# A change to a kernel

A Trainium2 kernel in Tile for eight cores. Each change is traced through the code before it is run; then its result is given, and at the end why.

## The inputs

From the reference program:

~~~python
kernel_name = 'mk_seq_preln_d1_jaxref_r4_49629d'
~~~

The reference program's inputs, by name, type and shape, before any split over the cores:

~~~text
L0_attn_x: bfloat16 [16, 512, 256]
L0_attn_wq: bfloat16 [256, 256]
L0_attn_bq: bfloat16 [256]
L0_attn_wk: bfloat16 [256, 256]
L0_attn_bk: bfloat16 [256]
L0_attn_wv: bfloat16 [256, 256]
L0_attn_bv: bfloat16 [256]
L0_attn_wbeta: bfloat16 [256, 16]
L0_attn_bbeta: bfloat16 [16]
L0_attn_wo: bfloat16 [256, 256]
L0_attn_bo: bfloat16 [256]
L0_attn_w1: bfloat16 [256, 1024]
L0_attn_b1: bfloat16 [1024]
L0_attn_w2: bfloat16 [1024, 256]
L0_attn_b2: bfloat16 [256]
L0_attn_ln1_scale: bfloat16 [256]
L0_attn_ln2_scale: bfloat16 [256]
L0_ffn_weight: bfloat16 [256, 256]
L0_ffn_disha: bfloat16 [64, 256]
~~~

## The kernel

This version passes the check below.

~~~python
import numpy as np
import ml_dtypes
import concourse.bass as bass
import concourse.tile as tile
from concourse import mybir
from concourse.kernels.custom_comms import mesh
BF = mybir.dt.bfloat16
F32 = mybir.dt.float32
I32 = mybir.dt.int32
AF = mybir.ActivationFunctionType
OP = mybir.AluOpType
AX = mybir.AxisListType
P = 128
MAGIC = float(0x5F3759DF)
LAG = 12.0
def input_shard_spec():
    return {"L0_attn_x": (("core_a", "core_b", "hbm"), None, None)}
def _consts():
    p = np.arange(P)
    c = np.zeros((P, 672), np.float32)
    c[:, 0:128] = np.eye(P)
    c[0, 128:256] = 1.0
    t = np.arange(32)
    c[:, 256:288] = (p[:, None] % 32 <= t[None, :]).astype(np.float32)
    c[:, 288:416] = (p[:, None] // 16 == p[None, :] // 16).astype(np.float32)
    tt = np.arange(16)
    c[:, 416:672] = -(tt[None, :] <= tt[:, None]).astype(np.float32).reshape(1, 256)
    f = np.zeros((P, 2), np.float32)
    f[:, 0] = (p % 32 < 16).astype(np.float32)
    f[:, 1] = (p % 32 >= 16).astype(np.float32)
    return c.astype(ml_dtypes.bfloat16), f
def kernel(tc, ins, outs):
    nc = tc.nc
    out = outs[0]
    x = ins["L0_attn_x"]
    g = {k[3:]: v for k, v in ins.items()}
    cb, cf = _consts()
    cb_d = nc.inline_tensor(cb)
    cf_d = nc.inline_tensor(cf)
    U4, H = 4, 16
    NS = U4 * H
    from contextlib import ExitStack
    with ExitStack() as es:
        W = es.enter_context(tc.tile_pool(name="w", bufs=1))
        S = es.enter_context(tc.tile_pool(name="s", bufs=2))
        S1 = es.enter_context(tc.tile_pool(name="s1", bufs=1))
        S4 = es.enter_context(tc.tile_pool(name="s4", bufs=4))
        PB = es.enter_context(tc.tile_pool(name="pb", bufs=7, space=bass.MemoryType.PSUM))
        PZ = es.enter_context(tc.tile_pool(name="pz", bufs=1, space=bass.MemoryType.PSUM))
        def bank(dt=F32):
            n = 512 if dt == F32 else 1024
            return PB.tile([P, n], dt, name="bank", tag="bank")
        xs = []
        for s in range(2):
            xt = W.tile([P, U4, 256], BF, name=f"x{s}")
            for b in range(2):
                (nc.sync if b == 0 else nc.scalar).dma_start(out=xt[:, 2 * b:2 * b + 2, :], in_=x[b, 256 * s:256 * s + 256].rearrange("(i p) d -> p i d", p=P))
            xs.append(xt)
            if s == 0:
                cst = W.tile([P, 672], BF, name="cst")
                nc.sync.dma_start(out=cst[:], in_=cb_d[:])
                wraw = W.tile([P, 2, 784], BF, name="wraw")
                lnb = W.tile([P, 14], BF, name="lnb")
                nc.scalar.dma_start(out=lnb[:, 0:2], in_=g["attn_ln1_scale"].rearrange("(k p) -> p k", p=P))
                for nm, o, n in (("attn_wq", 0, 256), ("attn_wk", 256, 256), ("attn_wv", 512, 256), ("attn_wbeta", 768, 16)):
                    nc.sync.dma_start(out=wraw[:, :, o:o + n], in_=g[nm].rearrange("(k p) n -> p k n", p=P))
        ident = cst[:, 0:128]
        onesrow = cst[:, 128:256]
        cmask = cst[:, 256:288]
        dmask = cst[:, 288:416]
        tmask = cst[:, 416:672]
        brow = W.tile([P, 528], BF, name="brow")
        brow2 = W.tile([P, 512], BF, name="brow2")
        nc.vector.memset(brow[:].bitcast(F32), 0.0)
        nc.gpsimd.memset(brow2[:], 0.0)
        for nm, o, n in (("attn_bk", 0, 256), ("attn_bv", 256, 256), ("attn_bbeta", 512, 16)):
            nc.scalar.dma_start(out=brow[0:1, o:o + n], in_=g[nm].rearrange("(o n) -> o n", o=1))
        nc.scalar.dma_start(out=lnb[:, 12:14], in_=g["attn_bq"].rearrange("(k p) -> p k", p=P))
        csf = W.tile([P, 2], F32, name="csf")
        nc.scalar.dma_start(out=csf[:], in_=cf_d[:])
        nc.scalar.dma_start(out=lnb[:, 2:4], in_=g["attn_ln2_scale"].rearrange("(k p) -> p k", p=P))
        nc.scalar.dma_start(out=lnb[:, 4:12], in_=g["attn_b1"].rearrange("(m p) -> p m", p=P))
        for nm, o in (("attn_bo", 0), ("attn_b2", 256)):
            nc.scalar.dma_start(out=brow2[0:1, o:o + 256], in_=g[nm].rearrange("(o n) -> o n", o=1))
        wo = W.tile([P, 2, 256], BF, name="wo")
        nc.sync.dma_start(out=wo[:], in_=g["attn_wo"].rearrange("(k p) n -> p k n", p=P))
        w1 = W.tile([P, 2, 1024], BF, name="w1")
        nc.sync.dma_start(out=w1[:], in_=g["attn_w1"].rearrange("(k p) n -> p k n", p=P))
        w2 = W.tile([P, 8, 256], BF, name="w2")
        nc.sync.dma_start(out=w2[:], in_=g["attn_w2"].rearrange("(k p) n -> p k n", p=P))
        wf = W.tile([P, 2, 256], BF, name="wf")
        nc.sync.dma_start(out=wf[:], in_=g["ffn_weight"].rearrange("(k p) n -> p k n", p=P))
        dsh = W.tile([P, 256], BF, name="dsh")
        nc.sync.dma_start(out=dsh[0:64, :], in_=g["ffn_disha"][:, :])
        nc.sync.dma_start(out=dsh[64:128, :], in_=g["ffn_disha"][:, :])
        lnf = W.tile([P, 14], F32, name="lnf")
        nc.vector.tensor_copy(out=lnf[:, 0:2], in_=lnb[:, 0:2])
        wqkv = W.tile([P, 2, 784], BF, name="wqkv")
        perm = lambda t_, o: t_[:, o:o + 16]
        for k in range(2):
            nc.vector.tensor_scalar(out=wqkv[:, k, 0:768], in0=wraw[:, k, 0:768], scalar1=lnf[:, k:k + 1], scalar2=None, op0=OP.mult)
            nc.vector.tensor_scalar(out=wqkv[:, k, 768:784].rearrange("p (j g q) -> p g j q", j=4, g=2), in0=wraw[:, k, 768:784].rearrange("p (g j q) -> p g j q", g=2, j=4), scalar1=lnf[:, k:k + 1], scalar2=None, op0=OP.mult)
        bbs = W.tile([P, 16], BF, name="bbs")
        nc.vector.tensor_copy(out=bbs[:].rearrange("p (j g q) -> p g j q", j=4, g=2), in_=brow[:, 512:528].rearrange("p (g j q) -> p g j q", g=2, j=4))
        nc.vector.tensor_copy(out=lnf[:, 2:14], in_=lnb[:, 2:14])
        Tbd = W.tile([P, NS, 128], BF, name="Tbd")
        Gbd = W.tile([P, NS, 128], BF, name="Gbd")
        Pbs = [W.tile([P, NS, 128], BF, name=f"Pb{s}") for s in range(2)]
        for t_ in (Gbd, Tbd, Pbs[0], Pbs[1]):
            nc.gpsimd.memset(t_[:].rearrange("p n t -> p (n t)").bitcast(F32), 0.0)
        def rsqrt(xin, n, tag, iters=2):
            y = S.tile([P, n], F32, name="rs_y" + tag)
            t = S.tile([P, n], F32, name="rs_t" + tag)
            nc.vector.tensor_scalar(out=y[:].bitcast(I32), in0=xin.bitcast(I32), scalar1=-0.5, scalar2=MAGIC, op0=OP.mult, op1=OP.add)
            for _ in range(iters):
                nc.vector.tensor_tensor(out=t[:], in0=xin, in1=y[:], op=OP.mult)
                nc.vector.scalar_tensor_tensor(out=t[:], in0=t[:], scalar=-0.5, in1=y[:], op0=OP.mult, op1=OP.mult)
                nc.vector.scalar_tensor_tensor(out=y[:], in0=t[:], scalar=1.5, in1=y[:], op0=OP.add, op1=OP.mult)
            return y
        state = {}
        pz = PZ.tile([P, 64], F32, name="pz")
        def front(s):
            mv = S.tile([P, U4, 2], F32, name="mv")
            for u in range(U4):
                st = S4.tile([P, 6], F32, name="st")
                nc.vector.bn_stats(out=st[:], in_=xs[s][:, u, :])
                nc.vector.bn_aggr(out=mv[:, u, :], in_=st[:])
            ve = S.tile([P, 2, U4], F32, name="ve")
            nc.vector.tensor_scalar(out=ve[:, 0, :], in0=mv[:, :, 1], scalar1=1e-5, scalar2=None, op0=OP.add)
            nc.vector.tensor_scalar(out=ve[:, 1, :], in0=mv[:, :, 1], scalar1=1.0 + 1e-6, scalar2=1e-11, op0=OP.mult, op1=OP.add)
            rs2 = rsqrt(ve[:].rearrange("p a u -> p (a u)"), 2 * U4, "a")
            rstd, rc = rs2[:, 0:U4], rs2[:, U4:2 * U4]
            x1 = W.tile([P, U4, 256], BF, name=f"x1_{s}")
            h = S1.tile([P, U4, 256], BF, name="h")
            for u in range(U4):
                nc.vector.tensor_scalar(out=h[:, u, :], in0=xs[s][:, u, :], scalar1=mv[:, u, 0:1], scalar2=rc[:, u:u + 1], op0=OP.subtract, op1=OP.mult)
                nc.gpsimd.tensor_scalar(out=x1[:, u, :], in0=xs[s][:, u, :], scalar1=mv[:, u, 0:1], scalar2=rstd[:, u:u + 1], op0=OP.subtract, op1=OP.mult)
            yield 1.5
            hT = S1.tile([P, 2, 512], BF, name="hT")
            for k in range(2):
                pt = bank(BF)
                for u in range(U4):
                    nc.tensor.transpose(pt[:, u * 128:(u + 1) * 128], h[:, u, k * 128:(k + 1) * 128], ident)
                nc.scalar.copy(out=hT[:, k, :], in_=pt[:, 0:512])
            yield 2
            KV = W.tile([P, U4, 2, 256], BF, name=f"KV{s}")
            ss = S.tile([P, U4, H], F32, name="ss")
            for u in range(U4):
                p1 = bank()
                for k in range(2):
                    nc.tensor.matmul(p1[:], lhsT=hT[:, k, u * 128:(u + 1) * 128], rhs=wqkv[:, k, 256:768], start=(k == 0), stop=False)
                nc.tensor.matmul(p1[:], lhsT=onesrow, rhs=brow[:, 0:512], start=False, stop=True)
                nc.scalar.copy(out=KV[:, u, :, :].rearrange("p a e -> p (a e)"), in_=p1[:])
                ksq = S.tile([P, 256], BF, name="ksq")
                nc.scalar.activation(out=ksq[:], in_=p1[:, 0:256], func=AF.Square)
                nc.vector.tensor_reduce(out=ss[:, u, :], in_=ksq[:].rearrange("p (h e) -> p h e", e=16), axis=AX.X, op=OP.add)
            yield 4
            pbt = bank()
            for u in range(U4):
                sl = slice(u * 16, u * 16 + 16)
                for k in range(2):
                    nc.tensor.matmul(pbt[:, sl], lhsT=hT[:, k, u * 128:(u + 1) * 128], rhs=wqkv[:, k, 768:784], start=(k == 0), stop=False)
                nc.tensor.matmul(pbt[:, sl], lhsT=onesrow, rhs=bbs[:], start=False, stop=True)
            bt = S.tile([P, NS], F32, name="bt")
            nc.scalar.activation(out=bt[:], in_=pbt[:, 0:64], func=AF.Tanh, scale=0.5)
            beta = S.tile([P, NS], BF, name="beta")
            nc.vector.tensor_scalar(out=beta[:], in0=bt[:], scalar1=0.5, scalar2=0.5, op0=OP.mult, op1=OP.add)
            ssf = ss[:].rearrange("p u h -> p (u h)")
            yk = rsqrt(ssf, NS, "k")
            nk = S.tile([P, U4, H], F32, name="nk")
            nkf = nk[:].rearrange("p u h -> p (u h)")
            nc.vector.tensor_tensor(out=nkf, in0=ssf, in1=yk[:], op=OP.mult)
            nc.vector.tensor_scalar(out=nkf, in0=nkf, scalar1=1e-6, scalar2=None, op0=OP.add)
            nc.vector.reciprocal(out=nkf, in_=nkf)
            for u in range(U4):
                kv_ = KV[:, u, 0, :].rearrange("p (h e) -> p h e", e=16)
                nc.vector.tensor_tensor(out=kv_, in0=kv_, in1=nk[:, u, :].unsqueeze(2).broadcast_to([P, H, 16]), op=OP.mult)
            yield 5
            KQT = W.tile([P, 2, 2, 512], BF, name=f"KQT{s}")
            KTm = S1.tile([P, 2, 2, 512], BF, name="KTm")
            for gi in range(2):
                pq = bank()
                for k in range(2):
                    nc.tensor.matmul(pq[:], lhsT=wqkv[:, k, gi * 128:(gi + 1) * 128], rhs=hT[:, k, :], start=(k == 0), stop=(k == 1))
                nc.scalar.activation(out=KQT[:, gi, 1, :], in_=pq[:], func=AF.Identity, bias=lnf[:, 12 + gi:13 + gi])
            pt = bank(BF)
            for gi in range(2):
                for u in range(U4):
                    nc.tensor.transpose(pt[:, gi * 512 + u * 128:gi * 512 + (u + 1) * 128], KV[:, u, 0, gi * 128:(gi + 1) * 128], ident)
            nc.scalar.copy(out=KQT[:, :, 0, :], in_=pt[:].rearrange("p (g n) -> p g n", g=2))
            for q in range(2):
                nc.vector.tensor_scalar(out=KTm[:, q, :, :], in0=KQT[:, :, 0, :], scalar1=csf[:, q:q + 1], scalar2=None, op0=OP.mult)
            yield 3
            Gc = S1.tile([P, NS, 32], BF, name="Gc")
            Pc = S1.tile([P, NS, 32], BF, name="Pc")
            for up in range(2):
                gb = [bank() for _ in range(4)]
                yield 0
                for u2 in range(2):
                    u = up * 2 + u2
                    for gq in range(4):
                        gi, q = gq // 2, gq % 2
                        for r in range(4):
                            tk = slice(u * 128 + 32 * r, u * 128 + 32 * r + 32)
                            for j in range(4):
                                sl = slice(32 * j, 32 * j + 32)
                                nc.tensor.matmul(gb[j][32 * r:32 * r + 32, (u2 * 4 + gq) * 64:(u2 * 4 + gq + 1) * 64].rearrange("p (a t) -> p a t", a=2),
                                                 lhsT=KTm[sl, q, gi, tk], rhs=KQT[sl, gi, :, tk], start=True, stop=True)
                for j in range(4):
                    src = gb[j][:].rearrange("p (u m a t) -> p u m a t", u=2, m=4, a=2)
                    dv = lambda t_: t_.rearrange("p (u j m) t -> p u j m t", u=4, j=4)[:, 2 * up:2 * up + 2, j, :, :]
                    nc.scalar.copy(out=dv(Gc[:]), in_=src[:, :, :, 0, :])
                    nc.vector.tensor_tensor(out=dv(Pc[:]), in0=src[:, :, :, 1, :], in1=cmask.unsqueeze(1).unsqueeze(1).broadcast_to([P, 2, 4, 32]), op=OP.mult)
            for r in range(4):
                nc.sync.dma_start(out=Pbs[s][32 * r:32 * r + 32, :, 32 * r:32 * r + 32], in_=Pc[32 * r:32 * r + 32, :, :])
            yield 6
            bl_p = bank(BF)
            for hf in range(2):
                sl = slice(64 * hf, 64 * hf + 64)
                nc.tensor.transpose(bl_p[sl, 0:64], beta[sl, :], cst[sl, 64 * hf:64 * hf + 64])
            nbl = S.tile([P, 4, 16], BF, name="nbl")
            nc.vector.tensor_scalar(out=nbl[:].rearrange("p u t -> p (u t)"), in0=bl_p[:, 0:64], scalar1=-1.0, scalar2=None, op0=OP.mult)
            BM = S1.tile([P, 16, 4, 16], BF, name="BM")
            for u in range(4):
                nc.gpsimd.tensor_tensor(out=BM[:, :, u, :], in0=tmask.rearrange("p (t j) -> p t j", t=16), in1=nbl[:, u, :].unsqueeze(1).broadcast_to([P, 16, 16]), op=OP.mult)
            AL = S1.tile([P, 16, 16, 4], BF, name="AL")
            for par in range(2):
                gl = bank(BF)
                for t in range(16):
                    for hf in range(2):
                        sl = slice(64 * hf, 64 * hf + 64)
                        nc.tensor.transpose(gl[sl, t * 64:(t + 1) * 64], Gc[sl, :, par * 16 + t], cst[sl, 64 * hf:64 * hf + 64])
                glv = gl[:].rearrange("p (t c q s) -> p c t q s", t=16, c=2, q=2)
                for c2 in range(2):
                    nc.vector.tensor_tensor(out=AL[:, :, :, c2 * 2 + par], in0=glv[:, c2, :, par, :], in1=nbl[:, c2 * 2 + par, :].unsqueeze(2).broadcast_to([P, 16, 16]), op=OP.mult)
            nc.gpsimd.memset(AL[:].rearrange("p t s u -> p (t s) u")[:, 0:256:17, :], 1.0)
            yield 5
            for t in range(1, 15):
                n = 15 - t
                tmp = S.tile([P, 56 * 4], BF, name="tmp")
                tv = tmp[:, 0:n * t * 4].rearrange("p (s j u) -> p s j u", s=n, j=t)
                nc.vector.tensor_tensor(out=tv, in0=AL[:, t + 1:16, t, :].unsqueeze(2).broadcast_to([P, n, t, 4]), in1=AL[:, t, 0:t, :].unsqueeze(1).broadcast_to([P, n, t, 4]), op=OP.mult)
                nc.vector.tensor_tensor(out=AL[:, t + 1:16, 0:t, :], in0=AL[:, t + 1:16, 0:t, :], in1=tv, op=OP.add)
            yield 8
            TL = S1.tile([P, 16, 4, 16], BF, name="TL")
            nc.vector.tensor_tensor(out=TL[:], in0=AL[:].rearrange("p t s u -> p t u s"), in1=BM[:], op=OP.mult)
            tp = bank(BF)
            for t in range(16):
                for hf in range(2):
                    sl = slice(64 * hf, 64 * hf + 64)
                    nc.tensor.transpose(tp[sl, t * 64:(t + 1) * 64], TL[sl, t, :, :].rearrange("p u s -> p (u s)"), cst[sl, 64 * hf:64 * hf + 64])
            Tc = S1.tile([P, NS, 2, 16], BF, name="Tc")
            for q in range(2):
                nc.scalar.activation(out=Tc[:, :, q, :], in_=tp[:].rearrange("p (t n) -> p n t", t=16), func=AF.Copy, scale=csf[:, q:q + 1])
            if s == 1:
                yield "X0"
            for r in range(4):
                nc.sync.dma_start(out=Gbd[32 * r:32 * r + 16, :, 32 * r + 16:32 * r + 32], in_=Gc[32 * r:32 * r + 16, :, 16:32])
            for r in range(4):
                nc.sync.dma_start(out=Tbd[32 * r:32 * r + 32, :, 32 * r:32 * r + 32], in_=Tc[32 * r:32 * r + 32, :, :, :].rearrange("p n q t -> p n (q t)"))
            yield 9
            Xf = S.tile([P, U4, 2, 256], BF, name="Xf")
            hslot = lambda hh: (hh % 8) // 2 * 4 + hh // 8 * 2 + hh % 2
            for u in range(U4):
                yield 2.5 if u else 0
                X0 = S.tile([P, 2, 256], BF, name="X0")
                B1 = S.tile([P, 2, 256], BF, name="B1")
                cv = lambda t_, hh: t_.rearrange("p (a e) -> p a e", a=2)[:, :, hh * 16:(hh + 1) * 16]
                fl = lambda t_: t_.rearrange("p a e -> p (a e)")
                pa = bank()
                for hh in range(H):
                    nc.tensor.matmul(cv(pa[:], hh), lhsT=Tbd[:, u * 16 + hslot(hh), :], rhs=KV[:, u, :, hh * 16:(hh + 1) * 16], start=True, stop=True)
                nc.scalar.mul(out=fl(X0[:]), in_=pa[:], mul=-1.0)
                pb_ = bank()
                nc.tensor.matmul(pb_[:], lhsT=ident, rhs=fl(KV[:, u, :, :]), start=True, stop=False)
                for hh in range(H):
                    nc.tensor.matmul(cv(pb_[:], hh), lhsT=Gbd[:, u * 16 + hslot(hh), :], rhs=X0[:, :, hh * 16:(hh + 1) * 16], start=False, stop=(hh == H - 1))
                nc.vector.tensor_copy(out=fl(B1[:]), in_=pb_[:])
                pc = bank()
                for hh in range(H):
                    nc.tensor.matmul(cv(pc[:], hh), lhsT=Tbd[:, u * 16 + hslot(hh), :], rhs=B1[:, :, hh * 16:(hh + 1) * 16], start=True, stop=True)
                nc.scalar.copy(out=fl(Xf[:, u, :, :]), in_=pc[:])
            done.add(f"X{s}")
            yield 10
            WTn = S.tile([P, 2, 512], BF, name="WTn")
            pt = bank(BF)
            for gi in range(2):
                for u in range(U4):
                    nc.tensor.transpose(pt[:, gi * 512 + u * 128:gi * 512 + (u + 1) * 128], Xf[:, u, 0, gi * 128:(gi + 1) * 128], ident)
            nc.scalar.mul(out=WTn[:].rearrange("p g n -> p (g n)"), in_=pt[:], mul=-1.0)
            yield 2
            Fb = S1.tile([P, 8, 4, 128], BF, name="Fb")
            Dc = S1.tile([P, 8, 4, 16], BF, name="Dc")
            for i2 in range(2):
                yield 4 if i2 else 0
                fb = [bank() for _ in range(4)]
                for bg in range(4):
                    b, gi = bg // 2, bg % 2
                    gs = slice(gi * 128, gi * 128 + 128)
                    for r in range(4):
                        qs = slice(32 * r, 32 * r + 32)
                        u = b * 2 + i2
                        nc.tensor.matmul(fb[r][:, bg * 128:(bg + 1) * 128], lhsT=Xf[qs, u, 0, gs], rhs=KV[qs, u, 0, gs], start=True, stop=True)
                for r in range(4):
                    nc.vector.scalar_tensor_tensor(out=Fb[:, i2 * 4 + r, :, :], in0=fb[r][:].rearrange("p (m n) -> p m n", m=4), scalar=-1.0, in1=dmask.unsqueeze(1).broadcast_to([P, 4, 128]), op0=OP.mult, op1=OP.mult)
                db = [bank() for _ in range(4)]
                for bg in range(4):
                    b, gi = bg // 2, bg % 2
                    u = b * 2 + i2
                    for j in range(4):
                        hs = slice(gi * 128 + 32 * j, gi * 128 + 32 * j + 32)
                        for r in range(4):
                            qs = slice(32 * r, 32 * r + 32)
                            nc.tensor.matmul(db[r][32 * j:32 * j + 32, bg * 32:(bg + 1) * 32], lhsT=KV[qs, u, 0, hs], rhs=Xf[qs, u, 1, hs], start=True, stop=True)
                for r in range(4):
                    dt_ = S.tile([P, 4, 16], F32, name="dt")
                    dv = db[r][:, 0:128].rearrange("p (m a e) -> p m a e", m=4, a=2)
                    nc.scalar.activation(out=dt_[:], in_=dv[:, :, 0, :], func=AF.Copy, scale=csf[:, 0:1])
                    nc.vector.scalar_tensor_tensor(out=Dc[:, i2 * 4 + r, :, :], in0=dv[:, :, 1, :], scalar=csf[:, 1:2], in1=dt_[:], op0=OP.mult, op1=OP.add)
            state[s] = dict(x1=x1, KV=KV, KQT=KQT, Xf=Xf, WTn=WTn, Fb=Fb, Dc=Dc)
        Zall = W.tile([P, 17, 64], BF, name="Zall")
        nc.gpsimd.memset(Zall[:, 0, :], 0.0)
        def scan(s):
            Fb, Dc = state[s]["Fb"], state[s]["Dc"]
            for cc in range(8):
                c = 8 * s + cc
                if c == 15:
                    break
                yield 0.7
                nc.tensor.matmul(pz[:], lhsT=ident, rhs=Dc[:, cc, :, :].rearrange("p m e -> p (m e)"), start=(c == 0), stop=True, skip_group_check=True)
                if c:
                    for bg in range(4):
                        nc.tensor.matmul(pz[:, bg * 16:(bg + 1) * 16], lhsT=Fb[:, cc, bg, :], rhs=Zall[:, c, bg * 16:(bg + 1) * 16], start=False, stop=True, skip_group_check=True)
                nc.vector.tensor_copy(out=Zall[:, c + 1, :], in_=pz[:])
        def attn_out(s):
            st = state[s]
            Xf, WTn, KQT, x1 = st["Xf"], st["WTn"], st["KQT"], st["x1"]
            Zw = S1.tile([P, 8, 4, 8, 16], BF, name="Zw")
            for cc in range(8):
                nc.gpsimd.tensor_tensor(out=Zw[:, cc, :, :, :], in0=Zall[:, 8 * s + cc, :].rearrange("p (m e) -> p m e", e=16).unsqueeze(2).broadcast_to([P, 4, 8, 16]),
                                        in1=dmask.rearrange("p (h e) -> p h e", e=16).unsqueeze(1).broadcast_to([P, 4, 8, 16]), op=OP.mult)
            yield 2
            ab = S1.tile([P, U4, 256], BF, name="ab")
            sa = S.tile([P, U4], F32, name="sa")
            st["ab"], st["sa"] = ab, sa
            for u in range(U4):
                b, i2 = u // 2, u % 2
                yield 2.5 if u else 0
                pu = bank()
                zs = lambda r, gi: Zw[:, i2 * 4 + r, b * 2 + gi, :, :].rearrange("p h e -> p (h e)")
                first = lambda r: s == 0 and i2 == 0 and r == 0
                nc.tensor.matmul(pu[:, 0:256], lhsT=ident, rhs=Xf[:, u, 1, :], start=True, stop=True, skip_group_check=True)
                for gi in range(2):
                    for r in range(4):
                        if not first(r):
                            nc.tensor.matmul(pu[32 * r:32 * r + 32, gi * 128:(gi + 1) * 128], lhsT=WTn[:, gi, u * 128 + 32 * r:u * 128 + 32 * r + 32], rhs=zs(r, gi), start=False, stop=True, skip_group_check=True)
                Uc = S.tile([P, 256], BF, name="Uc")
                nc.scalar.copy(out=Uc[:], in_=pu[:, 0:256])
                po = bank()
                for hh in range(H):
                    nc.tensor.matmul(po[:, hh * 16:(hh + 1) * 16], lhsT=Pbs[s][:, u * 16 + hslot_(hh), :], rhs=Uc[:, hh * 16:(hh + 1) * 16], start=(hh == 0), stop=True, skip_group_check=True)
                for gi in range(2):
                    for r in range(4):
                        if not first(r):
                            nc.tensor.matmul(po[32 * r:32 * r + 32, gi * 128:(gi + 1) * 128], lhsT=KQT[:, gi, 1, u * 128 + 32 * r:u * 128 + 32 * r + 32], rhs=zs(r, gi), start=False, stop=True, skip_group_check=True)
                ob = S.tile([P, 256], BF, name="ob")
                nc.scalar.copy(out=ob[:], in_=po[:, 0:256])
                pt = bank(BF)
                for k in range(2):
                    nc.tensor.transpose(pt[:, k * 128:(k + 1) * 128], ob[:, k * 128:(k + 1) * 128], ident)
                oT = S.tile([P, 2, 128], BF, name="oT")
                nc.vector.tensor_copy(out=oT[:].rearrange("p k t -> p (k t)"), in_=pt[:, 0:256])
                pa = bank()
                for k in range(2):
                    nc.tensor.matmul(pa[:, 0:256], lhsT=oT[:, k, :], rhs=wo[:, k, :], start=(k == 0), stop=False)
                nc.tensor.matmul(pa[:, 0:256], lhsT=ident, rhs=x1[:, u, :], start=False, stop=False)
                nc.tensor.matmul(pa[:, 0:256], lhsT=onesrow, rhs=brow2[:, 0:256], start=False, stop=True)
                nc.vector.tensor_copy(out=ab[:, u, :], in_=pa[:, 0:256])
                junk = S.tile([P, 256], BF, name="junk")
                nc.scalar.activation(out=junk[:], in_=pa[:, 0:256], func=AF.Square, accum_out=sa[:, u:u + 1])
        def back(s):
            st = state[s]
            ab, sa = st["ab"], st["sa"]
            ys = W.tile([P, U4, 256], BF, name=f"ys{s}")
            st["ys"] = ys
            nc.vector.tensor_scalar(out=sa[:], in0=sa[:], scalar1=1.0 / 256, scalar2=1e-6, op0=OP.mult, op1=OP.add)
            ra = rsqrt(sa[:], U4, "c")
            h2 = S1.tile([P, U4, 256], BF, name="h2")
            for u in range(U4):
                nc.vector.tensor_scalar(out=h2[:, u, :], in0=ab[:, u, :], scalar1=ra[:, u:u + 1], scalar2=None, op0=OP.mult)
            yield 3
            h2T = S1.tile([P, 2, 512], BF, name="h2T")
            for k in range(2):
                pt = bank(BF)
                for u in range(U4):
                    nc.tensor.transpose(pt[:, u * 128:(u + 1) * 128], h2[:, u, k * 128:(k + 1) * 128], ident)
                nc.scalar.copy(out=h2T[:, k, :], in_=pt[:, 0:512])
            gt = S1.tile([P, 8, 512], BF, name="gt")
            for m in range(8):
                yield 0.8
                pm = bank()
                for k in range(2):
                    nc.tensor.matmul(pm[:], lhsT=w1[:, k, m * 128:(m + 1) * 128], rhs=h2T[:, k, :], start=(k == 0), stop=(k == 1))
                nc.scalar.activation(out=gt[:, m, :], in_=pm[:], func=AF.Gelu_apprx_tanh, bias=lnf[:, 4 + m:5 + m])
            x2 = S1.tile([P, U4, 256], BF, name="x2")
            mv = S.tile([P, U4, 2], F32, name="mv2")
            for u in range(U4):
                yield 1
                pm = bank()
                for m in range(8):
                    nc.tensor.matmul(pm[:, 0:256], lhsT=gt[:, m, u * 128:(u + 1) * 128], rhs=w2[:, m, :], start=(m == 0), stop=False)
                nc.tensor.matmul(pm[:, 0:256], lhsT=ident, rhs=ab[:, u, :], start=False, stop=False)
                nc.tensor.matmul(pm[:, 0:256], lhsT=ident, rhs=xs[s][:, u, :], start=False, stop=False)
                nc.tensor.matmul(pm[:, 0:256], lhsT=onesrow, rhs=brow2[:, 256:512], start=False, stop=True)
                nc.scalar.copy(out=x2[:, u, :], in_=pm[:, 0:256])
                st6 = S4.tile([P, 6], F32, name="st6")
                nc.vector.bn_stats(out=st6[:], in_=pm[:, 0:256])
                nc.vector.bn_aggr(out=mv[:, u, :], in_=st6[:])
            v2 = S.tile([P, U4], F32, name="v2")
            nc.vector.tensor_scalar(out=v2[:], in0=mv[:, :, 1], scalar1=1e-5, scalar2=None, op0=OP.add)
            rs = rsqrt(v2[:], U4, "d")
            h3 = S1.tile([P, U4, 256], BF, name="h3")
            for u in range(U4):
                nc.vector.tensor_scalar(out=h3[:, u, :], in0=x2[:, u, :], scalar1=mv[:, u, 0:1], scalar2=rs[:, u:u + 1], op0=OP.subtract, op1=OP.mult)
            yield 3
            h3T = S1.tile([P, 2, 512], BF, name="h3T")
            for k in range(2):
                pt = bank(BF)
                for u in range(U4):
                    nc.tensor.transpose(pt[:, u * 128:(u + 1) * 128], h3[:, u, k * 128:(k + 1) * 128], ident)
                nc.vector.tensor_copy(out=h3T[:, k, :], in_=pt[:, 0:512])
            for u in range(U4):
                yield 0.8
                pf = bank()
                for k in range(2):
                    nc.tensor.matmul(pf[:, 0:256], lhsT=h3T[:, k, u * 128:(u + 1) * 128], rhs=wts["weff"][:, k, :], start=(k == 0), stop=False)
                nc.tensor.matmul(pf[:, 0:256], lhsT=ident, rhs=x2[:, u, :], start=False, stop=True)
                nc.scalar.copy(out=ys[:, u, :], in_=pf[:, 0:256])
        def gather(s, ys):
            every = (Pbs[0] if s == 0 else Tbd)[:].rearrange("p n t -> p (n t)").rearrange("p (r f) -> p r f", r=8)
            mesh.tile_mesh_allgather_device(tc, every, ys[:].rearrange("p u d -> p (u d)"), "R p f -> S p R f", replica_groups=[list(range(8))], stream=f"g{s}")
            for r in range(8):
                for b in range(2):
                    nc.sync.dma_start(out=out[2 * r + b, 256 * s:256 * s + 256].rearrange("(i p) d -> p i d", p=P), in_=every[:, r, b * 512:b * 512 + 512].rearrange("p (i d) -> p i d", i=2))
        hslot_ = lambda hh: (hh % 8) // 2 * 4 + hh // 8 * 2 + hh % 2
        wts = {}
        done = set()
        def weight_prep():
            for k in range(2):
                nc.vector.tensor_scalar(out=w1[:, k, :], in0=w1[:, k, :], scalar1=lnf[:, 2 + k:3 + k], scalar2=None, op0=OP.mult)
            wts["weff"] = weff = W.tile([P, 2, 256], BF, name="weff")
            pw = bank(BF)
            for ko in range(2):
                for kd in range(2):
                    nc.tensor.transpose(pw[:, kd * 256 + ko * 128:kd * 256 + ko * 128 + 128], wf[:, ko, kd * 128:(kd + 1) * 128], ident)
            nc.vector.tensor_tensor(out=weff[:], in0=pw[:, 0:512].rearrange("p (k n) -> p k n", k=2), in1=dsh[:].unsqueeze(1).broadcast_to([P, 2, 256]), op=OP.add)
        def stream(s):
            yield from front(s)
            if s == 1:
                yield "scan0"
            yield from scan(s)
            done.add(f"scan{s}")
            yield from attn_out(s)
            if s == 0:
                weight_prep()
            yield from back(s)
            gather(s, state[s]["ys"])
        clock = [0.0, LAG]
        live = [stream(0), stream(1)]
        need = [None, None]
        while any(live):
            k = min((k for k in range(2) if live[k] and (need[k] is None or need[k] in done)), key=lambda k: clock[k])
            if need[k] is not None:
                clock[k], need[k] = max(clock), None
            try:
                v = next(live[k])
                if isinstance(v, str):
                    need[k] = v
                else:
                    clock[k] += v
            except StopIteration:
                live[k] = None
~~~

## The check

Each version is built for the chip and then run in the instruction-level simulator with its race detector on. The run must end, and the outputs must be finite and agree with the reference within bounds. A version can fail by a data race, a semaphore race, a deadlock, NaN or inf, wrong values, a read of memory that it has not written, or a refusal by the build. The simulator fills memory that was never written with NaN and refuses most reads of bytes that still belong to an earlier tile. Tile gives a tile its slot at its first write; tiles of one tag take their slots in the order in which the code first writes them, while other ready work may be reordered; a deadlock over slots is found when the kernel is built. The race detector takes semaphore waits and drains, with what follows from them, as order. Queue order serves between TensorE's matmuls and transposes, except in the row-tile case below; on another engine it does not order a compute instruction's write after an earlier compute instruction's read, whatever the distance. It also counts as data races, when nothing orders them, two engines on one PSUM bank and 32-partition quadrant, reads included; two matmuls from different row tiles of one tiling mode into one bank and quadrant; and two Pool instructions in which different Q7 cores both read or both write the same 16 partitions, the cores being counted from each operand's start partition. A wait on an engine's compute instruction covers its earlier compute instructions. Most reads of SBUF or PSUM bytes last written under another tensor's name are refused, padding included.

## Change 1, to the kernel above

~~~diff
--- before.py
+++ after.py
@@ -38,6 +38,7 @@
     cb_d = nc.inline_tensor(cb)
     cf_d = nc.inline_tensor(cf)
     U4, H = 4, 16
+    UO = (0, 2, 1, 3)
     NS = U4 * H
     from contextlib import ExitStack
     with ExitStack() as es:
@@ -50,6 +51,9 @@
         def bank(dt=F32):
             n = 512 if dt == F32 else 1024
             return PB.tile([P, n], dt, name="bank", tag="bank")
+        warm = W.tile([P, 1], F32, name="warm")
+        nc.vector.memset(warm[:], 0.0)
+        nc.scalar.activation(out=warm[:], in_=warm[:], func=AF.Gelu_apprx_tanh)
         xs = []
         for s in range(2):
             xt = W.tile([P, U4, 256], BF, name=f"x{s}")
@@ -241,7 +245,7 @@
                 tv = tmp[:, 0:n * t * 4].rearrange("p (s j u) -> p s j u", s=n, j=t)
                 nc.vector.tensor_tensor(out=tv, in0=AL[:, t + 1:16, t, :].unsqueeze(2).broadcast_to([P, n, t, 4]), in1=AL[:, t, 0:t, :].unsqueeze(1).broadcast_to([P, n, t, 4]), op=OP.mult)
                 nc.vector.tensor_tensor(out=AL[:, t + 1:16, 0:t, :], in0=AL[:, t + 1:16, 0:t, :], in1=tv, op=OP.add)
-            yield 8
+            yield 9
             TL = S1.tile([P, 16, 4, 16], BF, name="TL")
             nc.vector.tensor_tensor(out=TL[:], in0=AL[:].rearrange("p t s u -> p t u s"), in1=BM[:], op=OP.mult)
             tp = bank(BF)
@@ -256,32 +260,28 @@
                 yield "X0"
             for r in range(4):
                 nc.sync.dma_start(out=Gbd[32 * r:32 * r + 16, :, 32 * r + 16:32 * r + 32], in_=Gc[32 * r:32 * r + 16, :, 16:32])
-            for r in range(4):
-                nc.sync.dma_start(out=Tbd[32 * r:32 * r + 32, :, 32 * r:32 * r + 32], in_=Tc[32 * r:32 * r + 32, :, :, :].rearrange("p n q t -> p n (q t)"))
-            yield 9
+            for r, eng in ((2, nc.scalar.copy), (0, nc.vector.tensor_copy), (3, nc.gpsimd.tensor_copy), (1, nc.vector.tensor_copy)):
+                eng(out=Tbd[32 * r:32 * r + 32, :, 32 * r:32 * r + 32], in_=Tc[32 * r:32 * r + 32, :, :, :].rearrange("p n q t -> p n (q t)"))
+            yield 3
             Xf = S.tile([P, U4, 2, 256], BF, name="Xf")
             hslot = lambda hh: (hh % 8) // 2 * 4 + hh // 8 * 2 + hh % 2
-            for u in range(U4):
-                yield 2.5 if u else 0
-                X0 = S.tile([P, 2, 256], BF, name="X0")
-                B1 = S.tile([P, 2, 256], BF, name="B1")
-                cv = lambda t_, hh: t_.rearrange("p (a e) -> p a e", a=2)[:, :, hh * 16:(hh + 1) * 16]
-                fl = lambda t_: t_.rearrange("p a e -> p (a e)")
-                pa = bank()
-                for hh in range(H):
-                    nc.tensor.matmul(cv(pa[:], hh), lhsT=Tbd[:, u * 16 + hslot(hh), :], rhs=KV[:, u, :, hh * 16:(hh + 1) * 16], start=True, stop=True)
-                nc.scalar.mul(out=fl(X0[:]), in_=pa[:], mul=-1.0)
-                pb_ = bank()
-                nc.tensor.matmul(pb_[:], lhsT=ident, rhs=fl(KV[:, u, :, :]), start=True, stop=False)
-                for hh in range(H):
-                    nc.tensor.matmul(cv(pb_[:], hh), lhsT=Gbd[:, u * 16 + hslot(hh), :], rhs=X0[:, :, hh * 16:(hh + 1) * 16], start=False, stop=(hh == H - 1))
-                nc.vector.tensor_copy(out=fl(B1[:]), in_=pb_[:])
-                pc = bank()
-                for hh in range(H):
-                    nc.tensor.matmul(cv(pc[:], hh), lhsT=Tbd[:, u * 16 + hslot(hh), :], rhs=B1[:, :, hh * 16:(hh + 1) * 16], start=True, stop=True)
-                nc.scalar.copy(out=fl(Xf[:, u, :, :]), in_=pc[:])
+            cv = lambda t_, hh: t_.rearrange("p (a e) -> p a e", a=2)[:, :, hh * 16:(hh + 1) * 16]
+            fl = lambda t_: t_.rearrange("p a e -> p (a e)")
+            XB = S1.tile([P, 2, U4, 2, 256], BF, name="XB", tag="gt")
+            X0, B1 = XB[:, 0], XB[:, 1]
+            def apply(M, src, evac):
+                for u in UO:
+                    pa = bank()
+                    for hh in range(H):
+                        nc.tensor.matmul(cv(pa[:], hh), lhsT=M[:, u * 16 + hslot(hh), :], rhs=src[:, u, :, hh * 16:(hh + 1) * 16], start=True, stop=True)
+                    evac(u, pa)
+            apply(Tbd, KV, lambda u, pa: nc.scalar.mul(out=fl(X0[:, u]), in_=pa[:], mul=-1.0))
+            yield 2
+            apply(Gbd, X0, lambda u, pa: nc.vector.tensor_tensor(out=fl(B1[:, u]), in0=pa[:], in1=fl(KV[:, u]), op=OP.add))
+            yield 2
+            apply(Tbd, B1, lambda u, pa: nc.scalar.copy(out=fl(Xf[:, u]), in_=pa[:]))
             done.add(f"X{s}")
-            yield 10
+            yield 3
             WTn = S.tile([P, 2, 512], BF, name="WTn")
             pt = bank(BF)
             for gi in range(2):
@@ -292,7 +292,7 @@
             Fb = S1.tile([P, 8, 4, 128], BF, name="Fb")
             Dc = S1.tile([P, 8, 4, 16], BF, name="Dc")
             for i2 in range(2):
-                yield 4 if i2 else 0
+                yield 3 if i2 else 0
                 fb = [bank() for _ in range(4)]
                 for bg in range(4):
                     b, gi = bg // 2, bg % 2
@@ -320,64 +320,91 @@
             state[s] = dict(x1=x1, KV=KV, KQT=KQT, Xf=Xf, WTn=WTn, Fb=Fb, Dc=Dc)
         Zall = W.tile([P, 17, 64], BF, name="Zall")
         nc.gpsimd.memset(Zall[:, 0, :], 0.0)
+        def widen(s, cc):
+            Zw = state[s]["Zw"]
+            eng = nc.vector if cc % 2 == 0 else nc.gpsimd
+            eng.tensor_tensor(out=Zw[:, cc, :, :, :], in0=Zall[:, 8 * s + cc, :].rearrange("p (m e) -> p m e", e=16).unsqueeze(2).broadcast_to([P, 4, 8, 16]),
+                              in1=dmask.rearrange("p (h e) -> p h e", e=16).unsqueeze(1).broadcast_to([P, 4, 8, 16]), op=OP.mult)
         def scan(s):
             Fb, Dc = state[s]["Fb"], state[s]["Dc"]
+            state[s]["Zw"] = S1.tile([P, 8, 4, 8, 16], BF, name="Zw")
             for cc in range(8):
                 c = 8 * s + cc
-                if c == 15:
-                    break
+                if c < 15:
+                    nc.tensor.matmul(pz[:], lhsT=ident, rhs=Dc[:, cc, :, :].rearrange("p m e -> p (m e)"), start=(c == 0), stop=True, skip_group_check=True)
+                    if c:
+                        for bg in range(4):
+                            nc.tensor.matmul(pz[:, bg * 16:(bg + 1) * 16], lhsT=Fb[:, cc, bg, :], rhs=Zall[:, c, bg * 16:(bg + 1) * 16], start=False, stop=True, skip_group_check=True)
+                    nc.vector.tensor_copy(out=Zall[:, c + 1, :], in_=pz[:])
+                if c:
+                    widen(s, cc)
                 yield 0.7
-                nc.tensor.matmul(pz[:], lhsT=ident, rhs=Dc[:, cc, :, :].rearrange("p m e -> p (m e)"), start=(c == 0), stop=True, skip_group_check=True)
-                if c:
-                    for bg in range(4):
-                        nc.tensor.matmul(pz[:, bg * 16:(bg + 1) * 16], lhsT=Fb[:, cc, bg, :], rhs=Zall[:, c, bg * 16:(bg + 1) * 16], start=False, stop=True, skip_group_check=True)
-                nc.vector.tensor_copy(out=Zall[:, c + 1, :], in_=pz[:])
         def attn_out(s):
             st = state[s]
-            Xf, WTn, KQT, x1 = st["Xf"], st["WTn"], st["KQT"], st["x1"]
-            Zw = S1.tile([P, 8, 4, 8, 16], BF, name="Zw")
-            for cc in range(8):
-                nc.gpsimd.tensor_tensor(out=Zw[:, cc, :, :, :], in0=Zall[:, 8 * s + cc, :].rearrange("p (m e) -> p m e", e=16).unsqueeze(2).broadcast_to([P, 4, 8, 16]),
-                                        in1=dmask.rearrange("p (h e) -> p h e", e=16).unsqueeze(1).broadcast_to([P, 4, 8, 16]), op=OP.mult)
-            yield 2
+            Xf, WTn, KQT, x1, Zw = st["Xf"], st["WTn"], st["KQT"], st["x1"], st["Zw"]
             ab = S1.tile([P, U4, 256], BF, name="ab")
             sa = S.tile([P, U4], F32, name="sa")
             st["ab"], st["sa"] = ab, sa
-            for u in range(U4):
-                b, i2 = u // 2, u % 2
-                yield 2.5 if u else 0
+            Uc = S1.tile([P, U4, 256], BF, name="Uc")
+            ob = S1.tile([P, U4, 256], BF, name="ob")
+            oT = S1.tile([P, 2, U4, 128], BF, name="oT")
+            pair = lambda t_: t_.rearrange("p (b e) -> p b e", b=2)
+            uv = lambda t_, i2: t_.rearrange("p (b i) e -> p b i e", b=2)[:, :, i2, :]
+            for i2 in range(2):
                 pu = bank()
-                zs = lambda r, gi: Zw[:, i2 * 4 + r, b * 2 + gi, :, :].rearrange("p h e -> p (h e)")
+                zs = lambda r, b, gi: Zw[:, i2 * 4 + r, b * 2 + gi, :, :].rearrange("p h e -> p (h e)")
                 first = lambda r: s == 0 and i2 == 0 and r == 0
-                nc.tensor.matmul(pu[:, 0:256], lhsT=ident, rhs=Xf[:, u, 1, :], start=True, stop=True, skip_group_check=True)
-                for gi in range(2):
-                    for r in range(4):
-                        if not first(r):
-                            nc.tensor.matmul(pu[32 * r:32 * r + 32, gi * 128:(gi + 1) * 128], lhsT=WTn[:, gi, u * 128 + 32 * r:u * 128 + 32 * r + 32], rhs=zs(r, gi), start=False, stop=True, skip_group_check=True)
-                Uc = S.tile([P, 256], BF, name="Uc")
-                nc.scalar.copy(out=Uc[:], in_=pu[:, 0:256])
+                for b in range(2):
+                    u, o = b * 2 + i2, b * 256
+                    nc.tensor.matmul(pu[:, o:o + 256], lhsT=ident, rhs=Xf[:, u, 1, :], start=(b == 0), stop=True, skip_group_check=True)
+                for b in range(2):
+                    u, o = b * 2 + i2, b * 256
+                    for gi in range(2):
+                        for r in range(4):
+                            if not first(r):
+                                nc.tensor.matmul(pu[32 * r:32 * r + 32, o + gi * 128:o + (gi + 1) * 128], lhsT=WTn[:, gi, u * 128 + 32 * r:u * 128 + 32 * r + 32], rhs=zs(r, b, gi), start=False, stop=True, skip_group_check=True)
+                nc.scalar.copy(out=uv(Uc[:], i2), in_=pair(pu[:]))
+                yield 1.5
                 po = bank()
-                for hh in range(H):
-                    nc.tensor.matmul(po[:, hh * 16:(hh + 1) * 16], lhsT=Pbs[s][:, u * 16 + hslot_(hh), :], rhs=Uc[:, hh * 16:(hh + 1) * 16], start=(hh == 0), stop=True, skip_group_check=True)
-                for gi in range(2):
-                    for r in range(4):
-                        if not first(r):
-                            nc.tensor.matmul(po[32 * r:32 * r + 32, gi * 128:(gi + 1) * 128], lhsT=KQT[:, gi, 1, u * 128 + 32 * r:u * 128 + 32 * r + 32], rhs=zs(r, gi), start=False, stop=True, skip_group_check=True)
-                ob = S.tile([P, 256], BF, name="ob")
-                nc.scalar.copy(out=ob[:], in_=po[:, 0:256])
+                z0 = s == 0 and i2 == 0
+                def intra(st0):
+                    for b in range(2):
+                        u, o = b * 2 + i2, b * 256
+                        for hh in range(H):
+                            nc.tensor.matmul(po[:, o + hh * 16:o + (hh + 1) * 16], lhsT=Pbs[s][:, u * 16 + hslot_(hh), :], rhs=Uc[:, u, hh * 16:(hh + 1) * 16], start=(st0 and b == 0 and hh == 0), stop=True, skip_group_check=True)
+                if z0:
+                    intra(True)
+                for b in range(2):
+                    u, o = b * 2 + i2, b * 256
+                    for gi in range(2):
+                        for r in range(4):
+                            if not first(r):
+                                nc.tensor.matmul(po[32 * r:32 * r + 32, o + gi * 128:o + (gi + 1) * 128], lhsT=KQT[:, gi, 1, u * 128 + 32 * r:u * 128 + 32 * r + 32], rhs=zs(r, b, gi), start=(not z0 and b == 0 and gi == 0), stop=True, skip_group_check=True)
+                if not z0:
+                    intra(False)
+                nc.vector.tensor_copy(out=uv(ob[:], i2), in_=pair(po[:]))
+                yield 1.5
                 pt = bank(BF)
+                for b in range(2):
+                    u = b * 2 + i2
+                    for k in range(2):
+                        nc.tensor.transpose(pt[:, (k * 2 + b) * 128:(k * 2 + b + 1) * 128], ob[:, u, k * 128:(k + 1) * 128], ident)
                 for k in range(2):
-                    nc.tensor.transpose(pt[:, k * 128:(k + 1) * 128], ob[:, k * 128:(k + 1) * 128], ident)
-                oT = S.tile([P, 2, 128], BF, name="oT")
-                nc.vector.tensor_copy(out=oT[:].rearrange("p k t -> p (k t)"), in_=pt[:, 0:256])
+                    (nc.scalar.copy if k else nc.vector.tensor_copy)(out=uv(oT[:, k], i2), in_=pair(pt[:, k * 256:(k + 1) * 256]))
+                yield 1
                 pa = bank()
-                for k in range(2):
-                    nc.tensor.matmul(pa[:, 0:256], lhsT=oT[:, k, :], rhs=wo[:, k, :], start=(k == 0), stop=False)
-                nc.tensor.matmul(pa[:, 0:256], lhsT=ident, rhs=x1[:, u, :], start=False, stop=False)
-                nc.tensor.matmul(pa[:, 0:256], lhsT=onesrow, rhs=brow2[:, 0:256], start=False, stop=True)
-                nc.vector.tensor_copy(out=ab[:, u, :], in_=pa[:, 0:256])
-                junk = S.tile([P, 256], BF, name="junk")
-                nc.scalar.activation(out=junk[:], in_=pa[:, 0:256], func=AF.Square, accum_out=sa[:, u:u + 1])
+                for b in range(2):
+                    u, o = b * 2 + i2, b * 256
+                    for k in range(2):
+                        nc.tensor.matmul(pa[:, o:o + 256], lhsT=oT[:, k, u, :], rhs=wo[:, k, :], start=(k == 0), stop=False)
+                    nc.tensor.matmul(pa[:, o:o + 256], lhsT=ident, rhs=x1[:, u, :], start=False, stop=False)
+                    nc.tensor.matmul(pa[:, o:o + 256], lhsT=onesrow, rhs=brow2[:, 0:256], start=False, stop=True)
+                for b in range(2):
+                    u, o = b * 2 + i2, b * 256
+                    junk = S.tile([P, 256], BF, name="junk")
+                    nc.scalar.activation(out=junk[:], in_=pa[:, o:o + 256], func=AF.Square, accum_out=sa[:, u:u + 1])
+                nc.vector.tensor_copy(out=uv(ab[:], i2), in_=pair(pa[:]))
+                yield 1
         def back(s):
             st = state[s]
             ab, sa = st["ab"], st["sa"]
~~~

### Trace

1. Hunks in order.
- `UO = (0, 2, 1, 3)` is a Python order for `u`.
- `warm` is a [P,1] F32 tile in `W`, with a VectorE memset and an in-place ScalarE gelu.
- `yield 8` becomes 9.
- The four `Tbd` DMAs become copies on ScalarE (r=2), VectorE (r=0, 1) and Pool (r=3).
- X0/B1 move into `XB`, tag "gt", in `S1`, with three passes of four banks.
- Some later yields shorten.
- `Zw` is created in `scan` and filled by `widen`, alternating VectorE and Pool.
- `attn_out` handles two `u` per bank, and `Uc`, `ob`, `oT` move to `S1`.

2. `warm`: the memset writes it before the gelu reads it, under one name. gelu(0) is 0 and nothing else reads it. This closes.

3. Space. `S` loses X0 and B1 (2x1024 each) and Uc, ob, oT (2x512 each), 7168 B in all. `S1` gains 3x2048 = 6144 B. `XB` is 2x4x2x256x2 = 8192 B, equal to `gt` at 8x512x2. `Zw` keeps its size. The footprint shrinks even with `warm` added.

4. Does the shared tag "gt" (bufs=1) lock up? By the clock:
- Stream 0 writes X0 at 38.5, B1 at 40.5, and reads B1 last at 42.5.
- Stream 1 reaches `"X0"` at 47.5 and is raised to 50.5, writes `XB` at 53.5 and finishes at 57.5.
- Stream 0 ends `scan` at 56.1 and `attn_out` at 66.1, and writes `gt` first at 69.9. It last reads it at 79.5.
- Stream 1 restarts at 66.1, ends `scan` at 71.7 and `attn_out` at 81.7, and writes `gt` at 85.5.

The four lifetimes are disjoint in code order.

5. `ab` (bufs=1): stream 1 first writes it at 75.7, while stream 0's `rhs=ab[:, u, :]` matmuls run to 79.5. Stream 1's `pa` then holds one bank of seven. The remaining `pm` banks need neither that bank nor the new `ab`, so stream 0 drains and the slot frees. `Uc`, `ob` and `oT` of stream 0 end before stream 1's first writes (after 71.7). `Zw` of stream 0 is last read at 62.6, before 66.1.

6. `apply`. Every matmul has `start=True` on its own columns and nothing adds afterwards, so clearing bits leaves data intact. The identity matmul that added KV is gone; `in0=pa[:], in1=fl(KV[:, u]), op=OP.add` replaces it. One PSUM input is legal for VectorE. B1 = KV + G·X0 as before. `UO` visits each `u` once.

7. `pu`: b=0 has `start=True` with M=128, clearing bits in all four quadrants of the bank. b=1 (columns 256:512) finds clear bits and overwrites. The WTn terms add to set columns. Correct.

8. `po`, z0 case: `intra(True)` starts at b=0, hh=0 and clears the bank; the other columns overwrite, then KQT terms add for r=1..3. Other case: `start=(not z0 and b == 0 and gi == 0)` fires for r=0..3, each clearing its own quadrant. The Trainium skill's PSUM page gives the zero region as bank × quadrants written, so r=1 does not disturb r=0. gi=1 and b=1 overwrite clear columns, and `intra(False)` adds everywhere. Correct.

9. `widen`. For s=0, cc=0 is skipped, and `first(r)` skips the only reads of `Zw[:, 0]`. c=1 reads `Zall[1]`, written in the trip before; c=8 reads `Zall[8]` from scan 0's last trip; c=15 reads `Zall[15]` from c=14. No unwritten read occurs.

10. `oT`: the transposes fill (k*2+b)*128, and `pair(pt[:, k*256:...])` gives b by 128; `uv` puts it at u = 2b+i2, which `oT[:, k, u, :]` reads. ScalarE and VectorE share the `pt` bank, as they share `pa`; Tile serializes same-bank pairs within a tensor.

11. The `Tbd` copies. The shapes are [32, 64, 32] against [32, 64, (2 16)], bf16, same partitions in and out, so they are legal. Readers of the previous stream's `Tbd` (`apply`, third pass) and the new readers are tracked by tile history.

12. The Pool copy: `(3, nc.gpsimd.tensor_copy)` reads `Tc[96:128]` and writes `Tbd[96:128]`. Its operands start at partition 96, so by the check's counting core 0 takes 96–111 and core 1 takes 112–127. Every other printed Pool compute instruction covers 128 partitions from 0, where cores 6 and 7 take those partitions. Before the change no printed Pool compute instruction started off zero.

13. Is the copy ordered after the `Tbd` memset? The memset precedes BM on Pool; TL on VectorE waits for BM, `tp` for TL, Tc for `tp`, and the copy for Tc. A wait covers earlier Pool work, so that pair closes.

14. Are the other Pool neighbours ordered? Stream 1's copy is issued at clock 50.5. Next come stream 0's odd-cc `widen` instructions, such as cc=1: they read `Zall` and `dmask` and write `Zw`, waiting for VectorE's `Zall` copy. That follows `pz`, Dc and Fb of stream 0, and none of these depends on stream 1's copy. Stream 1's first `apply` waits for the copy, but its TensorE work is written at 53.5, after cc=1.

15. Similarly stream 1's BM (33.5) is written before stream 0's copy (35.5). BM awaits TL0 and `nbl`; the copy awaits Tc0. No data edge joins them. The GPSIMD page says consecutive Pool instructions are no barrier between the cores.

16. Does disjoint data save these pairs? They touch different tiles, and tile history therefore creates no edge. The check's wording names the same 16 partitions and both-read pairs, which is about partitions rather than bytes. On that wording core 0 and core 6 on partitions 96–111 conflict. If the detector compared bytes, step 13 would clear the copy.

17. Weighing: arithmetic, accumulation flags, slots and space hold. The one standing fault is the Pool copy at start partition 96 beside full-width Pool instructions with no wait between them. The forecast is a data race, with passing possible if the builder orders such pairs or the detector asks for shared bytes.

Verdict before the run: it fails with a data race (chance of passing: 33 in 100).

### Result

The version passed the check.

## Why change 1 passed

A near version read memory that it had not written, or went out of bounds:

~~~text
concourse.bass_interp.WorkerFailure: Worker process crashed during simulation: 1 (exit code 1), 2 (exit code 1), 3 (exit code 1), 4 (exit code 1), 5 (exit code 1), 6 (exit code 1), 7 (exit code 1), 8 (exit code 1)
Worker 1 raised RuntimeError: Attempt to read data for psum tensor bank_2096 (id: 88) accessed memory that's potentially conflicting with
- bank_2008 (line 53, id: 83)
(The other workers' errors are in this exception's `raised`, and on stderr.)
~~~

From that version to this one:

~~~diff
--- before.py
+++ after.py
@@ -367,4 +367,12 @@
                 yield 1.5
                 po = bank()
+                z0 = s == 0 and i2 == 0
+                def intra(st0):
+                    for b in range(2):
+                        u, o = b * 2 + i2, b * 256
+                        for hh in range(H):
+                            nc.tensor.matmul(po[:, o + hh * 16:o + (hh + 1) * 16], lhsT=Pbs[s][:, u * 16 + hslot_(hh), :], rhs=Uc[:, u, hh * 16:(hh + 1) * 16], start=(st0 and b == 0 and hh == 0), stop=True, skip_group_check=True)
+                if z0:
+                    intra(True)
                 for b in range(2):
                     u, o = b * 2 + i2, b * 256
@@ -372,9 +380,7 @@
                         for r in range(4):
                             if not first(r):
-                                nc.tensor.matmul(po[32 * r:32 * r + 32, o + gi * 128:o + (gi + 1) * 128], lhsT=KQT[:, gi, 1, u * 128 + 32 * r:u * 128 + 32 * r + 32], rhs=zs(r, b, gi), start=(b == 0 and gi == 0), stop=True, skip_group_check=True)
-                for b in range(2):
-                    u, o = b * 2 + i2, b * 256
-                    for hh in range(H):
-                        nc.tensor.matmul(po[:, o + hh * 16:o + (hh + 1) * 16], lhsT=Pbs[s][:, u * 16 + hslot_(hh), :], rhs=Uc[:, u, hh * 16:(hh + 1) * 16], start=False, stop=True, skip_group_check=True)
+                                nc.tensor.matmul(po[32 * r:32 * r + 32, o + gi * 128:o + (gi + 1) * 128], lhsT=KQT[:, gi, 1, u * 128 + 32 * r:u * 128 + 32 * r + 32], rhs=zs(r, b, gi), start=(not z0 and b == 0 and gi == 0), stop=True, skip_group_check=True)
+                if not z0:
+                    intra(False)
                 nc.vector.tensor_copy(out=uv(ob[:], i2), in_=pair(po[:]))
                 yield 1.5
~~~

The fragile place is `po` for `s == 0` and `i2 == 0`. There `first(r)` skips the KQT matmuls of `r == 0`, so nothing but `intra` writes partitions 0–31.

The near version put `start=(b == 0 and gi == 0)` on the KQT matmuls and `start=False` on every `Pbs` matmul. In that trip quadrant 0 therefore got no `start`. The PSUM page gives the rule: `start` clears the written-bits of the bank only on the quadrants written, and a matmul without it adds wherever a bit is still set. The first `Pbs` matmul would thus add onto an earlier tile's bytes. The message fits: `bank_2096` is read over `bank_2008`. The message does not name `po`, but the two versions differ only in the matmuls into `po`, and the read is gone once quadrant 0 gets its `start`, so the refused tile is `po`.

In this version `if z0: intra(True)` runs first. Its `b == 0`, `hh == 0` matmul is 128 partitions high, so it clears all four quadrants; the other columns overwrite, and KQT adds for r = 1 to 3. In the other trips no `r` is skipped, and the four KQT starts clear one quadrant each. The kernel before the change was protected by `start=(hh == 0)` on full-height `Pbs` matmuls issued before KQT.

On a chip the near version would add stale sums without an error; not run.

The trace in hindsight. Step 17 went wrong; steps 14 to 16 hold as far as they speak of data edges and of the check's wording. Step 15 says "No data edge joins them" and step 17 turns that into "no wait between them". A missing dataflow edge between two Pool instructions does not show that the built program lacks a wait. Tile schedules the instructions and places the semaphores, and a wait on an engine's compute instruction covers that engine's earlier compute instructions.

The printed Python order fixes neither the Pool queue order of BM1, the copy at start partition 96 and the odd `widen` instructions, nor their waits. Step 17 saw the doubt, yet the forecast rested on the unseen schedule. The counting of cores in step 12 is right, and the hazard on trn2 is real; the run reported no such pair, and which waits ordered these ones is not printed.

Step 8 did close the real risk: it gave `intra(True)` first and a per-quadrant clear otherwise. It did not say that `first(r)` leaves quadrant 0 without a KQT start, which is why `z0` exists. The slot clocks and byte sums of steps 3 to 5 recount correctly.

To carry over. When accumulating matmuls into one PSUM bank that is not zeroed first are reordered, check for every trip that begins a new accumulation, those with skipped matmuls included, that the first write in each 32-partition quadrant carries `start`. Under Tile, a missing data edge between two Pool instructions is a question about the schedule and not yet a race.
